# A change to a kernel

A Trainium2 kernel in raw Bass. Each change is traced through the code before it is run; then its result is given, and at the end why.

## The inputs

The reference program's inputs, by name, type and shape:

~~~text
L0_attn_a_x: float32 [1, 2048, 128]
L0_attn_a_w_attn: float32 [384, 128]
L0_attn_a_b_attn: float32 [384]
L0_attn_a_w_proj: float32 [128, 128]
L0_attn_a_b_proj: float32 [128]
L0_attn_b_q_w: float32 [128, 128]
L0_attn_b_q_b: float32 [128]
L0_attn_b_k_w: float32 [128, 128]
L0_attn_b_k_b: float32 [128]
L0_attn_b_v_w: float32 [128, 128]
L0_attn_b_v_b: float32 [128]
L0_attn_b_o_w: float32 [128, 128]
L0_attn_b_o_b: float32 [128]
L0_attn_b_qn_scale: float32 [128]
L0_attn_b_kn_scale: float32 [128]
L0_ffn_router_w: float32 [16, 128]
L0_ffn_correction_bias: float32 [16]
L0_ffn_gate_w: float32 [16, 128, 32]
L0_ffn_up_w: float32 [16, 128, 32]
L0_ffn_down_w: float32 [16, 32, 128]
L0_ffn_shared_gate_w: float32 [256, 128]
L0_ffn_shared_up_w: float32 [256, 128]
L0_ffn_shared_down_w: float32 [128, 256]
L1_attn_a_qkv: float32 [128, 3, 16, 64]
L1_attn_a_out_w: float32 [16, 64, 128]
L1_attn_a_rpe_bias: float32 [16, 256]
L1_attn_b_Wq: float32 [128, 128]
L1_attn_b_bq: float32 [128]
L1_attn_b_Wk: float32 [128, 128]
L1_attn_b_bk: float32 [128]
L1_attn_b_Wv: float32 [128, 128]
L1_attn_b_bv: float32 [128]
L1_attn_b_Wo: float32 [128, 128]
L1_attn_b_bo: float32 [128]
L1_ffn_Wg: float32 [128, 8]
L1_ffn_W1: float32 [8, 128, 512]
L1_ffn_b1: float32 [8, 512]
L1_ffn_W2: float32 [8, 512, 128]
L1_ffn_b2: float32 [8, 128]
~~~

## The kernel

This version passes the check below. Parts that the changes do not touch are left out, as marked.

~~~python
from contextlib import ExitStack
import numpy as np
import concourse.bass as bass
from concourse import mybir
F32 = mybir.dt.float32
BF16 = mybir.dt.bfloat16
I32 = mybir.dt.int32
U16 = mybir.dt.uint16
ALU = mybir.AluOpType
ACT = mybir.ActivationFunctionType
AX = mybir.AxisListType
T = 2048
NT = 16
# ... lines 14 to 19 left out
    def wait_ge(self, sem, value):
        if value > self.seen.get(sem.name, 0):
            self.e.wait_ge(sem, value)
            self.seen[sem.name] = value
class Ring:
    def __init__(self, size):
        self.size, self.head, self.live, self.at, self.over = size, 0, [], {}, {}
    def place(self, u, n):
        at = self.head if self.head + n <= self.size else 0
# ... lines 29 to 31 left out
        self.at[u], self.head = at, at + n
class TileOrder:
    def __init__(self, units, tiles, extras, space, bias):
        self.units, self.steps, self.no, self.kinds = units, [], {}, {}
        self.slot, self.before = {}, {}
        self.scored, self.turned = Ring(space[0]), Ring(space[1])
# ... lines 38 to 50 left out
        at = {"score": 0, "turn": 0, "close": 0, "shift": 0}
# ... lines 52 to 105 left out
        while True:
# ... lines 107 to 113 left out
            if kind == "score":
# ... lines 115 to 117 left out
                W = min(1024, 128 * (units[u][0] + 1) - 1024 * i)
# ... lines 119 to 194 left out
class GroupOrder:
    def __init__(self, units, pieces, extras, rings, space, prefer):
        self.units, self.steps, self.no, self.kinds = units, [], {}, {}
        self.slot, self.before = {}, {}
        self.evict, taken = {}, {"scalar": 0, "vector": 0}
        self.ring, self.ring_before, ring_of = {}, {}, []
        self.at = Ring(space)
# ... lines 202 to 210 left out
        last, at = None, {"score": 0, "turn": 0, "pv": 0, "mix": 0}
# ... lines 212 to 258 left out
        while at["mix"] < n:
# ... lines 260 to 271 left out
            if kind in ("score", "extra"):
# ... lines 273 to 276 left out
                if kind == "score":
                    u, i = step[1], step[3]
                    lo, hi = pieces(units[u][1])[i]
# ... lines 280 to 334 left out
def build(nc, a, out, stages):
    ctx = ExitStack()
    with ctx:
        A = ctx.enter_context(nc.sbuf_tensor("arena", [128, 53200], F32))
        PS = ctx.enter_context(nc.psum_tensor("ps", [128, 4096], F32))
        scr = {n: nc.dram_tensor(f"scr_{n}", [3, 128, T], BF16, kind="Internal").ap() for n in "qk"}
        by_head = {n: nc.dram_tensor(f"by_head_{n}", [16, k, 8, T], BF16, kind="Internal").ap() for n, k in (("q", 3), ("k", 5))}
# ... lines 342 to 344 left out
        def sem(name):
            return ctx.enter_context(nc.semaphore(name))
        def reg(at, n):
            return A[:, at:at + n]
        X = reg(0, 2048)
        HT = reg(2048, 2048)
        CST = reg(4096, 656)
        IDN, ONE, LST, BLK, PRE = (CST[:, 128 * i:128 * i + 128] for i in range(5))
        DEL = CST[:, 640:656]
        SM = reg(4880, 752)
        D0 = 5632
        def bank(b, n=512, o=0):
            return PS[:, 512 * b + o:512 * b + o + n]
        def tile(r, t):
            return r[:, 128 * t:128 * t + 128]
        def cols(r, c, n=512):
            return r[:, n * c:n * c + n]
# ... lines 362 to 364 left out
        x_ready = sem("x_ready")
        d_rpe, d_far, d_skew, d_skew_row, rpe_built = sem("d_rpe"), sem("d_far"), sem("d_skew"), sem("d_skew_row"), sem("rpe_built")
        ln_stats, ln_var, ln_eps, ln_sqrt = sem("ln_stats"), sem("ln_var"), sem("ln_eps"), sem("ln_sqrt")
        ln_rstd, ln_rows, ln_turned, ln_ht = sem("ln_rstd"), sem("ln_rows"), sem("ln_turned"), sem("ln_ht")
        qkv_made, qkv_biased = sem("qkv_made"), sem("qkv_biased")
        d_weights = sem("d_weights")
        stacked = [sem(f"stacked{i}") for i in range(7)]
# ... lines 372 to 402 stand in the diff
            e.dma_start(fend, CR[0:16, 129:130]).then_inc(d_far, 16)
# ... lines 404 to 407 left out
        def rpe_vector(e, w):
# ... lines 409 to 413 left out
            e.tensor_scalar(CU[0:16, 383:512], CU[0:16, 127:256], 0.0, CU[0:16, 382:383], ALU.mult, ALU.add).then_inc(rpe_built, 1)
            w.wait_ge(rpe_built, 3)
            e.tensor_copy(CR[0:16, :], CU[0:16, ::-1]).then_inc(rpe_built, 1)
        def start_sync(e, w):
            e.dma_start(by_tile(X), a["L0_attn_a_x"].rearrange("b (t p) c -> p (b t) c", p=128)).then_inc(d_x, 16)
# ... lines 419 to 427 left out
        def stage1():
            NF = [reg(D0 + 64 * t * (t + 1), 128 * (t + 1)) for t in range(NT)]
            AT = D0 + 17408
            space = (10112, 4992)
            ST = AT + sum(space)
            KS = reg(ST, 8192).bitcast(BF16)
            QS = [reg(ST + 8192 + 1024 * i, 1024).bitcast(BF16) for i in range(3)]
# ... lines 435 to 445 left out
            turned, evicted = sem("a_turned"), sem("a_evicted")
# ... lines 447 to 450 left out
            def qkv_sync(e, w):
# ... lines 452 to 465 left out
                for c in range(4):
                    for n, (_, j) in enumerate(terms):
                        at = 64 * (c % 2) + 8 * n
                        dst = KS[at:at + 8, :].rearrange("p (h c x) -> p h c x", h=16, c=2)[:, :, c // 2, :]
                        e.dma_start(dst, scr["k"][j].rearrange("(h d) x -> d h x", h=16)[:, :, 512 * c:512 * c + 512]).then_inc(d_k, 16)
            def split(e, w, n):
                i, j = n // 5, n % 5
                src = (k_t, q_t)[i] if j < 2 else rest
# ... lines 474 to 573 left out
            def sums_vector(e, w):
                w.wait_ge(evicted, 8)
                e.memset(cacc, 0.0).then_inc(f_carry, 1)
                for t in range(NT):
                    W = 128 * (t + 1)
# ... lines 579 to 603 left out
            def search_vector(e, w):
# ... lines 605 to 611 left out
                def settle(k, i):
                    lo, hi = edges(i)
# ... lines 614 to 650 left out
            def search_tensor(e, w):
# ... lines 652 to 654 left out
                for n, (k, i, t) in enumerate(counts):
                    W = 128 * (t + 1)
# ... lines 657 to 682 left out
            tiles = [t for x in pairs for t in x]
# ... lines 684 to 696 left out
            divided, flipped, added, placed = sem("a_divided"), sem("a_flipped"), sem("a_added"), sem("a_placed")
# ... lines 698 to 722 left out
            def scored_block(u, g):
                W = 128 * (units[u][0] + 1)
# ... lines 725 to 751 left out
            def attend_sync(e, w):
                for r, t in enumerate(tiles):
# ... lines 754 to 756 left out
                    for n, (i, _) in enumerate(terms):
                        for half in range(2):
                            at = 64 * half + 8 * n
                            dst = QS[r % 3][at:at + 8, :].rearrange("p (h x) -> p h x", h=16)
# ... lines 761 to 859 left out
            def attend_scalar(e, w):
                w.wait_ge(d_skew, 16)
                for step in plan.steps:
# ... lines 863 to 868 left out
                    if kind == "turn":
# ... lines 870 to 874 left out
                        W = 128 * blocks(units[u][0], kc)
                        src = PS[:, 512 * b:512 * b + 1024].rearrange("p (h x) -> p h x", h=2)[:, :, 0:W]
# ... lines 877 to 896 left out
            def attend_vector(e, w):
# ... lines 898 to 906 left out
                for step in plan.steps:
                    kind, u = step[:2]
                    if kind == "score":
                        g, i = step[2:]
                        t, k = units[u][0], plan.no[step]
                        lo, hi = 1024 * i, min(1024 * (i + 1), 128 * (t + 1))
# ... lines 913 to 986 left out
            def gpsimd(e, w):
                qkv_gpsimd(e, w)
# ... lines 989 to 996 stand in the diff
            RW = reg(o, 16); o += 16
            CB = reg(o, 16); o += 16
            HR = reg(o, 2048); o += 2048
            H = reg(o, 12288); o += 12288
# ... lines 1001 to 1003 left out
            EXP = [reg(o + 2048 * i, 2048) for i in range(4)]; o += 8192
            hv = H.rearrange("p (m n) -> p m n", m=6)
            v3 = lambda x: x.rearrange("p (t e) -> p t e", t=NT)
            sm = SM[:, 160:176]
# ... lines 1008 to 1010 left out
            ln = stage - 1
            def sync(e, w):
                w.wait_ge(x_ready, stage - 1)
                e.dma_start(W12, a["moe_w1"]).then_inc(moe["d_w"], 16)
                e.dma_start(WD.rearrange("p (k c) -> p k c", k=6), a["moe_w2"].rearrange("k p c -> p k c")).then_inc(moe["d_w"], 16)
                e.dma_start(RW, a["router_wT"]).then_inc(moe["d_w"], 16)
# ... lines 1017 to 1053 stand in the diff
                    w.wait_ge(moe["made"], 48 * r + 2 * k + 1)
# ... lines 1055 to 1060 stand in the diff
                    ins.then_inc(moe["routed"], 1)
                    done[0] += 1
# ... lines 1063 to 1070 left out
                w.wait_ge(moe["scored"], r + 1)
                step(e.tensor_tensor(v3(sb), v3(sco), CB.unsqueeze(1).to_broadcast([128, NT, 16]), ALU.add))
                yield
                for dst, x, y, op in ((h64(hi1), s4[:, :, 0], s4[:, :, 1], ALU.max), (h64(lo1), s4[:, :, 0], s4[:, :, 1], ALU.min),
# ... lines 1075 to 1078 left out
                    w.wait_ge(moe["routed"], done[0])
                    step(e.tensor_tensor(dst, x, y, op))
# ... lines 1081 to 1121 left out
                step(e.tensor_reduce(sm, v3(t1), AX.X, ALU.add))
                yield
                w.wait_ge(moe["routed"], done[0])
                step(e.tensor_scalar(sm, sm, 1e-20, None, ALU.add))
                yield
                w.wait_ge(moe["routed"], done[0])
                step(e.reciprocal(sm, sm))
                yield
                w.wait_ge(moe["routed"], done[0])
                step(e.tensor_tensor(v3(cmb), v3(t1), sm.unsqueeze(2).to_broadcast([128, NT, 16]), ALU.mult))
                assert done[0] == N_ROUTE * (r + 1), done
            def vector(e, w):
                w.wait_ge(x_ready, stage - 1)
                layernorm_vector(e, w, ln, HR)
                w.wait_ge(moe["d_w"], 64 * (r + 1))
                router = route(e, w)
                for k, (m_, c) in enumerate(pairs):
                    w.wait_ge(moe["made"], 48 * r + 2 * k + 2)
                    w.wait_ge(moe["gated"], 24 * r + k + 1)
                    e.tensor_tensor(hv[:, m_, 512 * c:512 * c + 512], bank((2 * k + 1) % 4), SG[k % 4], ALU.mult).then_inc(moe["hidden"], 1)
                    for _ in range(7):
# ... lines 1143 to 1159 stand in the diff
                    e.tensor_scalar(EXP[m_].rearrange("p (t e h) -> p t e h", t=NT, e=4),
                                    v3(cmb)[:, :, 4 * m_:4 * m_ + 4].unsqueeze(3).to_broadcast([128, NT, 4, 32]),
                                    1.0, 1.0, ALU.mult, ALU.mult).then_inc(moe["spread"], 1)
            return {"sync": sync, "tensor": tensor, "vector": vector, "scalar": scalar, "gpsimd": gpsimd}
        def stage3():
            hi = D0 + 30240
            VP = reg(hi, 8192); hi += 8192
            COT, SIT = reg(hi, 2048), reg(hi + 2048, 2048); hi += 4096
            W = reg(hi, 640); hi += 640
# ... lines 1169 to 1175 stand in the diff
            SK = [[reg(S[gr] + 2048 + 1024 * hp, 1024).bitcast(BF16) for hp in range(2)] for gr in range(4)]
            RS = 10
            o = D0 + 16384
            PTR = [reg(o + 1024 * i, 1024) for i in range(RS)]; o += 1024 * RS
            TMP = [reg(o, 512), reg(o + 512, 512)]; o += 1024
            ON = reg(o, 2048); o += 2048
            assert o <= D0 + 30240
            QT, KT = reg(S[3], 2048), reg(S[3] + 2048, 2048)
            splits = [("k", KT, 0, S[2], 2048), ("q", QT[:, 0:1024], 0, S[0], 1024), ("q", QT[:, 1024:2048], 1024, S[0] + 1536, 1024)]
# ... lines 1185 to 1193 stand in the diff
            scores, weighed, pv_made, ended, back, halves, placed = (sem("b_scores"), sem("b_weighed"), sem("b_pv_made"), sem("b_ended"), sem("b_back"),
                                                                    sem("b_halves"), sem("b_placed"))
# ... lines 1196 to 1200 left out
            extra = {4: [("more", 4)], 7: [("more", 5)], 41: [("more", 6)], 45: [("more", 7)],
# ... lines 1202 to 1219 left out
                    slabs.append(s)
            slab = {x: n for n, x in enumerate(slabs)}
# ... lines 1222 to 1228 stand in the diff
                e.dma_start(VB, a["L0_attn_b_v_b"].unsqueeze(0).to_broadcast([128, 128])).then_inc(d_w, 16)
                e.dma_start(XB, a["L0_attn_b_o_b"].unsqueeze(0).to_broadcast([128, 128])).then_inc(d_w, 16)
# ... lines 1231 to 1239 left out
                def load_q(gr, qh, landed):
                    x = slice(1024 * qh, 1024 * qh + 1024)
                    for g in range(4):
                        h, r = 4 * g + gr, 64 * (g % 2)
                        src = by_head["q"][h].rearrange("j d x -> (j d) x")
                        e.dma_start(SQ[gr][g // 2][r:r + 48, x], src[:, x].unsqueeze(0).to_broadcast([2, 24, 1024])).then_inc(landed, 16)
                        e.dma_start(SQ[gr][g // 2][r + 48:r + 64, x], src[0:16, x]).then_inc(landed, 16)
                def load_k(gr, landed):
                    for g in range(4):
                        h, r = 4 * g + gr, 64 * (g % 2)
                        src = bass.AP(by_head["k"].tensor, h * 40 * T + 8 * T, [[8 * T, 2], [T, 24], [1, T]])
                        e.dma_start(SK[gr][g // 2][r:r + 48, :], src).then_inc(landed, 16)
                        e.dma_start(SK[gr][g // 2][r + 48:r + 64, :], by_head["k"][h, 0:2].rearrange("j d x -> (j d) x")).then_inc(landed, 16)
                w.wait_ge(x_ready, 2)
# ... lines 1254 to 1266 left out
                    load_q(gr, 1, stacked[0 if gr == 0 else 3 + gr])
            def parts(s, j):
# ... lines 1269 to 1278 stand in the diff
                    w.wait_ge(weighed, 2 * x[1] + x[2] + 1)
                else:
                    by, k = {"more": (read, 2 * x[1] + 2), "back": (placed, x[1] + 1), "on": (on_copied, x[1] + 1), "proj": (on_added, x[1] + 1)}[x[0]]
# ... lines 1282 to 1292 stand in the diff
                    w.wait_ge(ln_ht, 8 + c + 1)
# ... lines 1294 to 1308 stand in the diff
                        free(w, slab[s])
                        project(s[1])
                    if s[0] == "v":
                        c = s[1]
                        w.wait_ge(ln_ht, 8 + c + 1)
                        if c < 2:
                            w.wait_ge(read, 8)
                        else:
                            w.wait_ge(v_biased, 4 * c - 4)
                        for t in range(4 * c, 4 * c + 4):
                            m = e.matmul(bank(6 + c % 2, 128, 128 * (t % 4)), tile(HT, t), W[:, 512:640], start=True, stop=True)
                        m.then_inc(v_made, 1)
                    if s[0] == "score":
                        u, kt, c = halfs[s[1]]
                        gr, qh = units[u]
                        for hp in range(2):
                            n = slab["score", s[1], hp]
# ... lines 1326 to 1353 left out
                    if s[0] == "back":
# ... lines 1355 to 1357 left out
                        for t in range(8):
                            m = e.transpose(PS[:, at(n) + 128 * t:at(n) + 128 * t + 128], OS[:, 128 * t:128 * t + 128], IDN)
                        m.then_inc(back, 1)
                    if s[0] == "on":
                        n = slab[s]
                        w.wait_ge(placed, 4 + 4 * (s[1] // 2))
                        free(w, n)
                        for t in range(4):
                            m = e.transpose(PS[:, at(n) + 128 * t:at(n) + 128 * t + 128], tile(ON, 4 * s[1] + t), IDN)
                        m.then_inc(on_turned, 1)
                    if s[0] == "proj":
                        n = slab[s]
                        w.wait_ge(on_copied, s[1] + 1)
                        free(w, n)
                        for t in range(4):
                            m = e.matmul(PS[:, at(n) + 128 * t:at(n) + 128 * t + 128], tile(HT, 4 * s[1] + t), WG, start=True, stop=True)
                        m.then_inc(on_made, 1)
            def scalar(e, w):
# ... lines 1376 to 1388 stand in the diff
                    w.wait_ge(scores, k + 1)
                    if k >= RS:
                        w.wait_ge(pv_made, (k - RS) // 2 + 1)
# ... lines 1392 to 1417 stand in the diff
                    if n >= 2:
                        w.wait_ge(roped, n - 1)
                    e.scalar_tensor_tensor(cols((QT, KT)[i], c), PS[:, place_of(n):place_of(n) + 512], COLS[:, 2 + 2 * i:3 + 2 * i], cols(COT, c), ALU.add, ALU.mult).then_inc(read, 1)
                    e.scalar_tensor_tensor(TMP[n % 2], PS[:, place_of(n) + 512:place_of(n) + 1024], COLS[:, 3 + 2 * i:4 + 2 * i], cols(SIT, c), ALU.add, ALU.mult).then_inc(read, 1)
                def add_pairs(n):
                    i, c = chunks[n]
                    dst = cols((QT, KT)[i], c)
                    w.wait_ge(read, 2 * n + 2)
                    e.tensor_tensor(dst, dst, TMP[n % 2], ALU.add).then_inc(roped, 1)
                def split(s):
                    _, src, _, _, width = splits[s]
                    rest = HN[:, 0:width]
                    if s == 0:
                        w.wait_ge(roped, 6)
                        w.wait_ge(ln_turned, 12)
# ... lines 1433 to 1435 left out
                    e.tensor_copy(parts(s, 0), src).then_inc(part, 1)
                    w.wait_ge(part, 4 * s + 1)
                    e.tensor_tensor(rest, src, parts(s, 0), ALU.subtract).then_inc(part, 1)
# ... lines 1439 to 1442 left out
                def divide(u):
                    gr, qh = units[u]
                    n = slab["back", u]
                    rows = PS[:, at(n):at(n) + 1024].rearrange("p (t g w) -> p t g w", t=8, g=4)
                    w.wait_ge(back, u + 1)
                    e.tensor_scalar(RS8, rows[:, :, :, 8], 1e-8, None, ALU.add).then_inc(halves, 1)
                    w.wait_ge(halves, 2 * u + 1)
                    e.reciprocal(RS8, RS8).then_inc(halves, 1)
                    w.wait_ge(halves, 2 * u + 2)
                    e.tensor_tensor(on5[:, 8 * qh:8 * qh + 8, :, gr, :], rows[:, :, :, 0:8], RS8.unsqueeze(3).to_broadcast([128, 8, 4, 8]), ALU.mult).then_inc(placed, 1)
                def take_on(c):
                    n = slab["on", c]
                    w.wait_ge(on_turned, c + 1)
                    e.tensor_copy(cols(HT, c), PS[:, at(n):at(n) + 512]).then_inc(on_copied, 1)
                def add_on(c):
                    n = slab["proj", c]
                    w.wait_ge(on_made, c + 1)
                    return e.tensor_tensor(cols(X, c), cols(X, c), PS[:, at(n):at(n) + 512], ALU.add)
# ... lines 1461 to 1464 left out
                        f(n + 1)
# ... lines 1466 to 1472 stand in the diff
                    add_pairs(n)
                split(0)
                split(1)
                e.tensor_tensor(by_tile(X), by_tile(X), XB.unsqueeze(1).to_broadcast([128, NT, 128]), ALU.add)
                for u in range(8):
# ... lines 1478 to 1488 left out
                    for c in range(2):
# ... lines 1490 to 1492 left out
                        e.tensor_copy(cols(OS, c), bank(6 + c)).then_inc(ended, 1)
# ... lines 1494 to 1497 left out
                add_on(3).then_inc(x_ready, 1)
            def gpsimd(e, w):
                e.memset(VP, 1.0).then_inc(zeroed, 1)
            return {"sync": sync, "tensor": tensor, "vector": vector, "scalar": scalar, "gpsimd": gpsimd}
        def stage5():
# ... lines 1503 to 1509 left out
            AT = o; o += 12288
# ... lines 1511 to 1517 stand in the diff
            v_evicted = {"scalar": sem("c_v_evicted_s"), "vector": sem("c_v_evicted_v")}
# ... lines 1519 to 1521 left out
            scores, biased, exped, turned = sem("c_scores"), sem("c_biased"), sem("c_exped"), sem("c_turned")
# ... lines 1523 to 1527 left out
            def pieces(t):
                W = 128 * (t + 1)
# ... lines 1530 to 1551 left out
            def sync(e, w):
# ... lines 1553 to 1559 left out
                for i in range(2):
                    rows = slice(64 * i, 64 * i + 64)
# ... lines 1562 to 1568 left out
            def free(w, step):
# ... lines 1570 to 1576 left out
                elif x[0] == "turn":
# ... lines 1578 to 1580 left out
                else:
                    k = plan.no[x]
                    if k % 4 < 2:
                        w.wait_ge(q_ready, 2 + 2 * (k // 4) + k % 4 + 1)
                    else:
# ... lines 1586 to 1596 stand in the diff
                def project(gr, k, o):
                    i, c = parts[k]
                    for q in range(2):
                        m = e.matmul(PS[:, o + 512 * q:o + 512 * q + 512], WV[:, 1024 * i + 128 * gr:1024 * i + 128 * gr + 128],
                                     HT[:, 1024 * c + 512 * q:1024 * c + 512 * q + 512], start=True, stop=True)
                    m.then_inc(projected, 1)
                w.wait_ge(v_evicted["scalar"], 16)
                w.wait_ge(v_evicted["vector"], 16)
                for k in range(4):
                    if k >= 2:
                        w.wait_ge(q_ready, k - 1)
                    project(0, k, 1024 * (k % 2))
                for step in plan.steps:
                    kind, u = step[:2]
                    gr, t = units[u] if u < len(units) else (None, None)
                    if kind == "score":
                        lo, hi = pieces(t)[step[3]]
# ... lines 1614 to 1623 left out
                    if kind == "turn":
# ... lines 1625 to 1629 left out
                        for g in range(2):
                            block = slot(u, t, g)
                            for b in range(nb):
                                for half in range(2):
                                    rows = slice(64 * half, 64 * half + 64)
# ... lines 1635 to 1657 left out
            def evict(e, w, u, kc, by):
                for half in range(2):
                    if plan.evict[u, kc, half][0] != by:
                        continue
                    w.wait_ge(turned, plan.count(("turn", u, kc)))
# ... lines 1663 to 1665 left out
                    W = 128 * min(4, units[u][1] + 1 - 4 * kc)
                    o = base(("turn", u, kc)) + 512 * half
                    dst, src = halves(plan.ring[u, kc])[:, half, 0:W], PS[:, o:o + W]
                    if by == "scalar":
                        e.copy(dst, src).then_inc(evicted_by["scalar"], 1)
                    else:
                        e.tensor_copy(dst, src).then_inc(evicted_by["vector"], 1)
            def take_q(e, w, gr, c, o):
# ... lines 1674 to 1676 left out
                e.tensor_scalar(QK5[gr % 2][0][:, 1024 * c:1024 * c + 1024], PS[:, o:o + 1024], 0.125, None, ALU.mult).then_inc(q_ready, 1)
            def take_k(e, w, gr, c, o):
                w.wait_ge(projected, 4 * gr + 2 + c + 1)
                if gr >= 2:
                    w.wait_ge(scores, 2 * last_score(16 * (gr - 1) - 1))
# ... lines 1682 to 1688 stand in the diff
                for c in range(2):
                    take_k(e, w, 0, c, 1024 * c)
                for step in plan.steps:
# ... lines 1692 to 1695 left out
                    if kind == "exp":
# ... lines 1697 to 1703 left out
                        e.activation(block, block, ACT.Exp, bias=mxs[:, col:col + 1], scale=-1.0, accum_out=sums(u)[:, g:g + 1]).then_inc(exped, 1)
                    if kind == "turn":
                        evict(e, w, *step[1:], "scalar")
                    if kind == "keep":
                        w.wait_ge(pv_made, plan.last_pv(u))
                        if u >= 2:
                            w.wait_ge(mixed, u - 1)
# ... lines 1711 to 1717 stand in the diff
                    e.tensor_copy(V[:, 512 * n:512 * n + 512], bank(n % 4)).then_inc(v_evicted["vector"], 1)
                for c in range(2):
                    take_q(e, w, 0, c, 1024 * c)
                w.wait_ge(v_made, 2 * NT)
                for i in range(2):
                    e.memset(WO[64 - 64 * i:128 - 64 * i, i, :], 0.0).then_inc(zeroed, 1)
                for step in plan.steps:
                    kind, u = step[:2]
                    gr, t = units[u] if u < len(units) else (None, None)
                    if kind == "score":
                        i = step[3]
                        ps = pieces(t)
                        lo, hi = ps[i]
                        for g in range(2):
# ... lines 1732 to 1736 left out
                            if over is not None:
                                w.wait_ge(turned, plan.last_turn(over))
# ... lines 1739 to 1779 left out
        def stage_ec(r, stage):
# ... lines 1781 to 1789 left out
            HR = reg(o, 2048); o += 2048
# ... lines 1791 to 1813 left out
            ln = stage - 1
# ... lines 1815 to 1837 left out
            def tensor(e, w):
# ... lines 1839 to 1847 left out
                def hidden(n):
# ... lines 1849 to 1961 left out
            def vector(e, w):
# ... lines 1963 to 2063 left out
                def scale(x):
                    w.wait_ge(ec["down"], f0 + x + 1)
                    w.wait_ge(ec["ready"], 4 * (f0 + x) + 4)
                    w.wait_ge(ec["scaled"], 2 * (f0 + x))
                    e.tensor_tensor(by_list(TY), by_list(bank(3 + x % 2)), tile(B2, x + 2).unsqueeze(1).to_broadcast([128, 4, 128]), ALU.add).then_inc(ec["scaled"], 1)
                    w.wait_ge(ec["scaled"], 2 * (f0 + x) + 1)
                    if f0 + x >= 2:
                        w.wait_ge(ec["d_added"], 64 * (f0 + x - 1))
                    e.tensor_tensor(by_list(Y[x % 2]), by_list(TY), GT[:, 4 * x:4 * x + 4].unsqueeze(2).to_broadcast([128, 4, 128]), ALU.mult).then_inc(ec["scaled"], 1)
# ... lines 2073 to 2134 left out
        def stage7():
# ... lines 2136 to 2140 left out
            HR = reg(o, 2048); o += 2048
# ... lines 2142 to 2144 left out
            d_w, made, biased = d_weights, sem("f7_made"), sem("f7_biased")
# ... lines 2146 to 2182 left out
            def vector(e, w):
# ... lines 2184 to 2201 left out
                e.tensor_tensor_reduce(M, K, V, 1.0, 0.0, ALU.mult, ALU.add, kv).then_inc(normed, 1)
                e.tensor_reduce(ks, K, AX.X, ALU.add).then_inc(normed, 1)
                w.wait_ge(normed, 2)
                e.tensor_scalar(V, Q, ks, 1e-6, ALU.mult, ALU.add).then_inc(normed, 1)
                w.wait_ge(normed, 3)
                e.reciprocal(V, V).then_inc(normed, 1)
                w.wait_ge(normed, 4)
                e.scalar_tensor_tensor(Q, Q, kv, V, ALU.mult, ALU.mult).then_inc(normed, 1)
                for c in range(4):
                    w.wait_ge(mixed, c + 1)
                    e.tensor_tensor(by_four(cols(G, c)), by_four(bank(c)), BO.unsqueeze(1).to_broadcast([128, 4, 128]), ALU.add).then_inc(outed, 1)
                    w.wait_ge(gelu, c + 1)
                    x = e.tensor_tensor(cols(X, c), cols(X, c), cols(G, c), ALU.add)
                x.then_inc(x_ready, 1)
# ... lines 2216 to 2222 stand in the diff
            w.wait_ge(x_ready, len(stages))
            e.dma_start(out.rearrange("b (t p) c -> p (b t) c", p=128), by_tile(X)).then_inc(d_out, 16)
# ... lines 2225 to 2258 left out
def constants():
# ... lines 2260 to 2264 left out
    inv = (1.0 / np.float32(10000.0) ** (np.arange(0, 8, 2, dtype=np.float32) / np.float32(8))).astype(np.float32)
# ... lines 2266 to 2303 left out
~~~

## The check

Each version is built for the chip and then run in the instruction-level simulator with its race detector on. The run must end, and the outputs must be finite and agree with the reference within bounds. A version can fail by a data race, a semaphore race, a deadlock, NaN or inf, wrong values, a read of memory that it has not written, or a refusal by the build. The simulator fills memory that was never written with NaN and refuses most reads of bytes that still belong to an earlier tile.

## Change 1, to the kernel above

~~~diff
--- before.py
+++ after.py
@@ -372,31 +372,70 @@
         ln_st = SM[:, 0:96].rearrange("p (t s) -> p t s", t=NT)
         ln_mv = SM[:, 96:128].rearrange("p (t s) -> p t s", t=NT)
         ln_sd, ln_rs = SM[:, 128:144], SM[:, 144:160]
-        def layernorm_vector(e, w, r, rows):
-            for t in range(NT):
+        LN_HEAD = SM[:, 192:224].rearrange("p (a t) -> p a t", a=2)
+        LN_ROOT = SM[:, 272:304].rearrange("p (a t) -> p a t", a=2)
+        LN_REC = SM[:, 304:336].rearrange("p (a t) -> p a t", a=2)
+        LN_INV = SM[:, 256:272]
+        rms, rms_rec = sem("b_rms"), sem("b_rms_rec")
+        ROWS3, ROWS5 = reg(50216, 2048), reg(42512, 2048)
+        def norm_moments(e, w, r, c):
+            tiles, four = range(4 * c, 4 * c + 4), slice(4 * c, 4 * c + 4)
+            for t in tiles:
                 e.bn_stats(ln_st[:, t, :], tile(X, t)).then_inc(ln_stats, 1)
-            for t in range(NT):
+            for t in tiles:
                 w.wait_ge(ln_stats, 16 * r + t + 1)
                 e.bn_aggr(ln_mv[:, t, :], ln_st[:, t, :]).then_inc(ln_var, 1)
-            w.wait_ge(ln_var, 16 * r + 16)
-            e.tensor_scalar(ln_sd, ln_mv[:, :, 1], 1e-5, None, ALU.add).then_inc(ln_eps, 1)
-            w.wait_ge(ln_sqrt, r + 1)
-            e.reciprocal(ln_rs, ln_sd).then_inc(ln_rstd, 1)
-            w.wait_ge(ln_rstd, r + 1)
-            for t in range(NT):
+            w.wait_ge(ln_var, 16 * r + 4 * c + 4)
+            if r != 2:
+                e.tensor_scalar(ln_sd[:, four], ln_mv[:, four, 1], 1e-5, None, ALU.add).then_inc(ln_eps, 1)
+                return
+            e.tensor_scalar(LN_HEAD[:, 0, four], ln_mv[:, four, 1], 1e-5, None, ALU.add).then_inc(rms, 1)
+            w.wait_ge(rms, 3 * c + 1)
+            e.reciprocal(LN_INV[:, four], LN_HEAD[:, 0, four]).then_inc(rms, 1)
+            w.wait_ge(rms, 3 * c + 2)
+            e.tensor_tensor(LN_HEAD[:, 1, four], LN_INV[:, four], ln_mv[:, four, 1], ALU.mult).then_inc(rms, 1)
+            w.wait_ge(rms, 3 * c + 3)
+            e.tensor_scalar(LN_HEAD[:, 1, four], LN_HEAD[:, 1, four], 1e-8, None, ALU.add).then_inc(ln_eps, 1)
+        def norm_rows(e, w, r, c, rows):
+            four = slice(4 * c, 4 * c + 4)
+            w.wait_ge(ln_sqrt, 4 * r + c + 1)
+            if r != 2:
+                e.reciprocal(ln_rs[:, four], ln_sd[:, four]).then_inc(ln_rstd, 1)
+            else:
+                e.reciprocal(LN_REC[:, :, four], LN_ROOT[:, :, four]).then_inc(rms_rec, 1)
+                w.wait_ge(rms_rec, c + 1)
+                e.tensor_tensor(ln_rs[:, four], LN_REC[:, 0, four], LN_REC[:, 1, four], ALU.mult).then_inc(ln_rstd, 1)
+            w.wait_ge(ln_rstd, 4 * r + c + 1)
+            for t in range(4 * c, 4 * c + 4):
                 e.tensor_scalar(tile(rows, t), tile(X, t), ln_mv[:, t, 0:1], ln_rs[:, t:t + 1], ALU.subtract, ALU.mult).then_inc(ln_rows, 1)
-        def layernorm_scalar(e, w, r):
-            w.wait_ge(ln_eps, r + 1)
-            e.activation(ln_sd, ln_sd, ACT.Sqrt).then_inc(ln_sqrt, 1)
+        def norm_root(e, w, r, c):
+            four = slice(4 * c, 4 * c + 4)
+            w.wait_ge(ln_eps, 4 * r + c + 1)
+            src, dst = (LN_HEAD[:, :, four], LN_ROOT[:, :, four]) if r == 2 else (ln_sd[:, four], ln_sd[:, four])
+            e.activation(dst, src, ACT.Sqrt).then_inc(ln_sqrt, 1)
+        def norm_turn(e, w, r, c, rows, b):
+            for t in range(4 * c, 4 * c + 4):
+                w.wait_ge(ln_rows, 16 * r + t + 1)
+                m = e.transpose(bank(b, 128, 128 * (t % 4)), tile(rows, t), IDN)
+            m.then_inc(ln_turned, 1)
+        def norm_take(e, w, r, c, b):
+            w.wait_ge(ln_turned, 4 * r + c + 1)
+            e.copy(cols(HT, c), bank(b)).then_inc(ln_ht, 1)
+        def layernorm_vector(e, w, r, rows):
+            norm_moments(e, w, r, 0)
             for c in range(4):
-                w.wait_ge(ln_turned, 4 * r + c + 1)
-                e.copy(cols(HT, c), bank(c)).then_inc(ln_ht, 1)
+                if c < 3:
+                    norm_moments(e, w, r, c + 1)
+                norm_rows(e, w, r, c, rows)
+        def layernorm_scalar(e, w, r, b=0):
+            norm_root(e, w, r, 0)
+            for c in range(4):
+                if c < 3:
+                    norm_root(e, w, r, c + 1)
+                norm_take(e, w, r, c, b + c)
         def layernorm_tensor(e, w, r, rows):
-            for t in range(NT):
-                w.wait_ge(ln_rows, 16 * r + t + 1)
-                m = e.transpose(bank(t // 4, 128, 128 * (t % 4)), tile(rows, t), IDN)
-                if t % 4 == 3:
-                    m.then_inc(ln_turned, 1)
+            for c in range(4):
+                norm_turn(e, w, r, c, rows, c)
         def rpe_sync(e, w):
             e.dma_start(RP[0:16, :], a["L1_attn_a_rpe_bias"]).then_inc(d_rpe, 16)
             w.wait_ge(rpe_built, 4)
@@ -989,8 +1028,8 @@
                 sums_gpsimd(e, w)
                 attend_gpsimd(e, w)
             return {"sync": sync, "tensor": tensor, "vector": vector, "scalar": scalar, "gpsimd": gpsimd}
-        moe = {n: sem(f"m_{n}") for n in ("d_w", "logits", "scored", "routed", "made", "gated", "hidden", "spread", "turned", "scaled", "summed")}
-        def stage_moe(r, stage):
+        moe = {n: sem(f"m_{n}") for n in ("d_w", "logits", "scored", "routed", "made", "gated", "hidden", "spread", "turned", "scaled", "summed", "added")}
+        def stage_moe(r, stage, next_rows):
             o = D0
             W12 = reg(o, 1536); o += 1536
             WD = reg(o, 768); o += 768
@@ -1017,37 +1056,59 @@
                 e.dma_start(CB, a["L0_ffn_correction_bias"].unsqueeze(0).to_broadcast([128, 16])).then_inc(moe["d_w"], 16)
             def tensor(e, w):
                 w.wait_ge(x_ready, stage - 1)
-                layernorm_tensor(e, w, ln, HR)
+                norm_turn(e, w, ln, 0, HR, 4)
                 w.wait_ge(moe["d_w"], 64 * (r + 1))
-                for t in range(NT):
-                    w.wait_ge(ln_ht, 4 * ln + t // 4 + 1)
-                    m = e.matmul(bank(4, 16, 16 * t), tile(HT, t), RW, start=True, stop=True)
-                m.then_inc(moe["logits"], 1)
+                shared = [(t, m_) for t in range(NT) for m_ in (4, 5)]
                 for k, (m_, c) in enumerate(pairs):
+                    w.wait_ge(ln_ht, 4 * ln + c + 1)
                     for half in range(2):
                         b = (2 * k + half) % 4
                         if k >= 2:
                             w.wait_ge(moe["gated" if half == 0 else "hidden"], 24 * r + k - 1)
                         e.matmul(bank(b), tile(W12, m_ + 6 * half), cols(HT, c), start=True, stop=True).then_inc(moe["made"], 1)
-                n = 0
-                for c in range(4):
+                    if k == 0:
+                        norm_turn(e, w, ln, 1, HR, 5)
+                    if k == 1:
+                        norm_turn(e, w, ln, 2, HR, 6)
+                        norm_turn(e, w, ln, 3, HR, 7)
+                        w.wait_ge(ln_ht, 4 * ln + 4)
+                        for t in range(NT):
+                            m = e.matmul(bank(4, 16, 16 * t), tile(HT, t), RW, start=True, stop=True)
+                        m.then_inc(moe["logits"], 1)
+                    if k >= 8:
+                        t = k - 8
+                        w.wait_ge(moe["scored"], r + 1)
+                        w.wait_ge(moe["hidden"], 24 * r + 4 + t // 4 + 1)
+                        for m_ in (4, 5):
+                            e.matmul(bank(4 + t // 4, 128, 128 * (t % 4)), hv[:, m_, 128 * t:128 * t + 128], tile(WD, m_), start=(t % 4 == 0 and m_ == 4), stop=False)
+                def turn(c):
                     for m_ in range(4):
+                        n = 4 * c + m_
                         w.wait_ge(moe["spread"], 4 * r + m_ + 1)
-                        if n >= 3:
-                            w.wait_ge(moe["scaled"], 16 * r + n - 2)
+                        w.wait_ge(moe["hidden"], 24 * r + 24)
+                        if c:
+                            w.wait_ge(moe["scaled"], 16 * r + n - 3)
                         for t in range(4 * c, 4 * c + 4):
-                            m = e.transpose(bank(5 + n % 3, 128, 128 * (t % 4)), tile(EXP[m_], t), IDN)
+                            m = e.transpose(bank(m_, 128, 128 * (t % 4)), tile(EXP[m_], t), IDN)
                         m.then_inc(moe["turned"], 1)
-                        n += 1
-                    w.wait_ge(moe["hidden"], 24 * r + 24)
+                def routed(c):
                     w.wait_ge(moe["scaled"], 16 * r + 4 * c + 4)
                     for t in range(4 * c, 4 * c + 4):
-                        for m_ in range(6):
-                            m = e.matmul(bank(c, 128, 128 * (t % 4)), hv[:, m_, 128 * t:128 * t + 128], tile(WD, m_), start=(m_ == 0), stop=(m_ == 5))
+                        for m_ in range(4):
+                            m = e.matmul(bank(4 + c, 128, 128 * (t % 4)), hv[:, m_, 128 * t:128 * t + 128], tile(WD, m_), start=False, stop=(t % 4 == 3 and m_ == 3))
                     m.then_inc(moe["summed"], 1)
+                turn(0)
+                for c in range(4):
+                    if c < 3:
+                        turn(c + 1)
+                    if c == 3:
+                        norm_turn(e, w, stage, 0, next_rows, 4)
+                    routed(c)
+                for c in (1, 2):
+                    norm_turn(e, w, stage, c, next_rows, 4 + c)
             def scalar(e, w):
                 w.wait_ge(x_ready, stage - 1)
-                layernorm_scalar(e, w, ln)
+                layernorm_scalar(e, w, ln, 4)
                 w.wait_ge(moe["logits"], r + 1)
                 e.activation(sco, bank(4, 256), ACT.Sigmoid).then_inc(moe["scored"], 1)
                 for k, (m_, c) in enumerate(pairs):
@@ -1055,6 +1116,13 @@
                     if k >= 4:
                         w.wait_ge(moe["hidden"], 24 * r + k - 3)
                     e.activation(SG[k % 4], bank(2 * k % 4), ACT.Silu).then_inc(moe["gated"], 1)
+                w.wait_ge(moe["made"], 48 * r + 48)
+                norm_root(e, w, stage, 0)
+                norm_root(e, w, stage, 1)
+                norm_take(e, w, stage, 0, 4)
+                norm_root(e, w, stage, 2)
+                norm_take(e, w, stage, 1, 5)
+                norm_take(e, w, stage, 2, 6)
             def route(e, w):
                 done = [N_ROUTE * r]
                 def step(ins):
@@ -1143,17 +1211,32 @@
                         next(router, None)
                 for _ in router:
                     pass
-                n = 0
-                for c in range(4):
+                def scale(c):
                     for m_ in range(4):
                         dst = hv[:, m_, 512 * c:512 * c + 512]
-                        w.wait_ge(moe["turned"], 16 * r + n + 1)
+                        w.wait_ge(moe["turned"], 16 * r + 4 * c + m_ + 1)
                         w.wait_ge(moe["hidden"], 24 * r + 24)
-                        e.tensor_tensor(dst, dst, bank(5 + n % 3), ALU.mult).then_inc(moe["scaled"], 1)
-                        n += 1
+                        e.tensor_tensor(dst, dst, bank(m_), ALU.mult).then_inc(moe["scaled"], 1)
+                def add(c):
                     w.wait_ge(moe["summed"], 4 * r + c + 1)
-                    v = e.tensor_tensor(cols(X, c), cols(X, c), bank(c), ALU.add)
-                v.then_inc(x_ready, 1)
+                    v = e.tensor_tensor(cols(X, c), cols(X, c), bank(4 + c), ALU.add)
+                    if c == 3:
+                        v.then_inc(x_ready, 1)
+                        return
+                    v.then_inc(moe["added"], 1)
+                    w.wait_ge(moe["added"], 3 * r + c + 1)
+                    norm_moments(e, w, stage, c)
+                scale(0)
+                scale(1)
+                add(0)
+                scale(2)
+                norm_rows(e, w, stage, 0, next_rows)
+                add(1)
+                scale(3)
+                norm_rows(e, w, stage, 1, next_rows)
+                add(2)
+                norm_rows(e, w, stage, 2, next_rows)
+                add(3)
             def gpsimd(e, w):
                 w.wait_ge(moe["routed"], N_ROUTE * (r + 1))
                 for m_ in range(4):
@@ -1169,7 +1252,8 @@
             WG, VB, XB = (reg(hi + 128 * i, 128) for i in range(3)); hi += 384
             COLS = reg(hi, 6); hi += 8
             OS = reg(hi, 1024); hi += 1024
-            HN = reg(hi, 2048); hi += 2048
+            HN = ROWS3
+            assert hi == 50216; hi += 2048
             assert hi <= 52608
             S = [D0 + 4096 * gr for gr in range(4)]
             SQ = [[reg(S[gr] + 1024 * hp, 1024).bitcast(BF16) for hp in range(2)] for gr in range(4)]
@@ -1185,9 +1269,8 @@
             vp4 = VP.rearrange("p (t h w) -> p t h w", t=NT, h=16)
             on5 = ON.rearrange("p (t g r w) -> p t g r w", t=NT, g=4, r=4)
             RS8 = SM[:, 224:256].rearrange("p (t g) -> p t g", t=8)
-            ve, ms, inv = SM[:, 160:176], SM[:, 176:192], SM[:, 256:272]
-            root, rec, fac, warm = SM[:, 272:304], SM[:, 304:336], SM[:, 336:352], SM[:, 352:353]
-            d_w, rms, w_scaled, zeroed = d_weights, sem("b_rms"), sem("b_w_scaled"), sem("b_zeroed")
+            warm = SM[:, 352:353]
+            d_w, w_scaled, zeroed = d_weights, sem("b_w_scaled"), sem("b_zeroed")
             made, read, roped = sem("b_made"), sem("b_read"), sem("b_roped")
             v_made, v_biased = sem("b_v_made"), sem("b_v_biased")
             part, kept = sem("b_part"), sem("b_kept")
@@ -1222,7 +1305,7 @@
             def at(n):
                 return 1024 * (n % 3)
             def place_of(n):
-                return (2048, 3072)[n % 2] if n < 4 else at(slab["more", n])
+                return 1024 * n if n < 4 else at(slab["more", n])
             def sync(e, w):
                 e.dma_start(W, a["s3_wT"]).then_inc(d_w, 16)
                 e.dma_start(WG, a["s3_oT"]).then_inc(d_w, 16)
@@ -1269,10 +1352,7 @@
                 return reg(splits[s][3] + splits[s][4] // 2 * j, splits[s][4] // 2).bitcast(BF16)
             def free(w, n):
                 if n < 3:
-                    if n < 2:
-                        w.wait_ge(ln_ht, 12)
-                    else:
-                        w.wait_ge(read, 6)
+                    w.wait_ge(read, 2 * n + 2)
                     return
                 x = slabs[n - 3]
                 if x[0] == "score":
@@ -1282,11 +1362,6 @@
                     w.wait_ge(by, k)
             def tensor(e, w):
                 w.wait_ge(x_ready, 2)
-                def turn_rows(c):
-                    for t in range(4 * c, 4 * c + 4):
-                        w.wait_ge(ln_rows, 32 + t + 1)
-                        m = e.transpose(bank(c, 128, 128 * (t % 4)), tile(HN, t), IDN)
-                    m.then_inc(ln_turned, 1)
                 def project(n):
                     i, c = chunks[n]
                     w.wait_ge(w_scaled, 2)
@@ -1294,15 +1369,10 @@
                     for j in range(2):
                         m = e.matmul(PS[:, place_of(n) + 512 * j:place_of(n) + 512 * j + 512], W[:, 128 * (2 * i + j):128 * (2 * i + j) + 128], cols(HT, c), start=True, stop=True)
                     m.then_inc(made, 1)
-                turn_rows(0)
-                turn_rows(1)
-                project(0)
-                project(1)
-                turn_rows(2)
-                turn_rows(3)
-                w.wait_ge(read, 2)
-                project(2)
-                w.wait_ge(read, 4)
+                for n in range(3):
+                    project(n)
+                norm_turn(e, w, 2, 3, HN, 7)
+                w.wait_ge(ln_ht, 12)
                 project(3)
                 for s in steps:
                     if s[0] == "more":
@@ -1376,13 +1446,10 @@
                 w.wait_ge(d_w, 176)
                 for i in range(2):
                     e.activation(W[:, 256 * i:256 * i + 256], W[:, 256 * i:256 * i + 256], ACT.Copy, scale=COLS[:, i:i + 1]).then_inc(w_scaled, 1)
-                w.wait_ge(ln_eps, 3)
-                e.activation(root, SM[:, 160:192], ACT.Sqrt).then_inc(ln_sqrt, 1)
-                w.wait_ge(ln_sqrt, 3)
-                e.activation(warm, root[:, 0:1], ACT.Sigmoid)
-                for c in range(4):
-                    w.wait_ge(ln_turned, 8 + c + 1)
-                    e.copy(cols(HT, c), bank(c)).then_inc(ln_ht, 1)
+                norm_root(e, w, 2, 3)
+                w.wait_ge(ln_sqrt, 12)
+                e.activation(warm, LN_ROOT[:, 0, 0:1], ACT.Sigmoid)
+                norm_take(e, w, 2, 3, 7)
                 for k in range(512):
                     m, hp = divmod(k, 2)
                     n = slab["score", m, hp]
@@ -1392,26 +1459,8 @@
                     e.activation(PTR[k % RS], PS[:, at(n):at(n) + 1024], ACT.Sigmoid, scale=float(1 / np.sqrt(8.0))).then_inc(weighed, 1)
             def vector(e, w):
                 w.wait_ge(x_ready, 2)
-                for t in range(NT):
-                    e.bn_stats(ln_st[:, t, :], tile(X, t)).then_inc(ln_stats, 1)
-                for t in range(NT):
-                    w.wait_ge(ln_stats, 32 + t + 1)
-                    e.bn_aggr(ln_mv[:, t, :], ln_st[:, t, :]).then_inc(ln_var, 1)
-                w.wait_ge(ln_var, 48)
-                e.tensor_scalar(ve, ln_mv[:, :, 1], 1e-5, None, ALU.add).then_inc(rms, 1)
-                w.wait_ge(rms, 1)
-                e.reciprocal(inv, ve).then_inc(rms, 1)
-                w.wait_ge(rms, 2)
-                e.tensor_tensor(ms, inv, ln_mv[:, :, 1], ALU.mult).then_inc(rms, 1)
-                w.wait_ge(rms, 3)
-                e.tensor_scalar(ms, ms, 1e-8, None, ALU.add).then_inc(ln_eps, 1)
-                w.wait_ge(ln_sqrt, 3)
-                e.reciprocal(rec, root).then_inc(rms, 1)
-                w.wait_ge(rms, 4)
-                e.tensor_tensor(fac, rec[:, 0:16], rec[:, 16:32], ALU.mult).then_inc(ln_rstd, 1)
-                w.wait_ge(ln_rstd, 3)
-                for t in range(NT):
-                    e.tensor_scalar(tile(HN, t), tile(X, t), ln_mv[:, t, 0:1], fac[:, t:t + 1], ALU.subtract, ALU.mult).then_inc(ln_rows, 1)
+                norm_moments(e, w, 2, 3)
+                norm_rows(e, w, 2, 3, HN)
                 def turn_pairs(n):
                     i, c = chunks[n]
                     w.wait_ge(made, n + 1)
@@ -1466,7 +1515,7 @@
                 w.wait_ge(zeroed, 1)
                 for t in range(NT):
                     w.wait_ge(v_made, t // 4 + 1)
-                    e.scalar_tensor_tensor(vp4[:, t, :, 0:8], bank(6 + t // 4 % 2, 128, 128 * (t % 4)).rearrange("p (h w) -> p h w", h=16), root[:, 16 + t:17 + t],
+                    e.scalar_tensor_tensor(vp4[:, t, :, 0:8], bank(6 + t // 4 % 2, 128, 128 * (t % 4)).rearrange("p (h w) -> p h w", h=16), LN_ROOT[:, 1, t:t + 1],
                                            VB.rearrange("p (h w) -> p h w", h=16), ALU.mult, ALU.add).then_inc(v_biased, 1)
                 for n in (4, 5):
                     turn_pairs(n)
@@ -1511,7 +1560,8 @@
             PTR = o; o += 4096
             TMP = o; o += 256
             ACC = reg(o, 36); o += 36
-            HR = reg(PTR - 6144, 2048)
+            HR = ROWS5
+            assert AT <= 42512 and 44560 <= PTR
             assert o <= 53200, o
             mxs = SM[:, 160:288]
             d_w, d_out, zeroed, v_made = d_weights, sem("c_d_out"), sem("c_zeroed"), sem("c_v_made")
@@ -1586,11 +1636,11 @@
                         w.wait_ge(k_ready, 2 + 2 * (k // 4) + k % 4 - 1)
             def tensor(e, w):
                 w.wait_ge(x_ready, 4)
-                layernorm_tensor(e, w, 4, HR)
+                norm_turn(e, w, 4, 3, HR, 7)
                 w.wait_ge(d_w, 208)
                 for n in range(2 * NT):
                     t, c = divmod(n, 2)
-                    w.wait_ge(ln_ht, 16 + max(t // 4, min(n, 3)) + 1)
+                    w.wait_ge(ln_ht, 16 + t // 4 + 1)
                     if n >= 4:
                         w.wait_ge(v_evicted["vector" if n % 2 else "scalar"], n // 2 - 1)
                     e.matmul(bank(n % 4), tile(HT, t), WV[:, 2048 + 512 * c:2560 + 512 * c], start=True, stop=True).then_inc(v_made, 1)
@@ -1682,7 +1732,8 @@
                 e.copy(QK5[gr % 2][1][:, 1024 * c:1024 * c + 1024], PS[:, o:o + 1024]).then_inc(k_ready, 1)
             def scalar(e, w):
                 w.wait_ge(x_ready, 4)
-                layernorm_scalar(e, w, 4)
+                norm_root(e, w, 4, 3)
+                norm_take(e, w, 4, 3, 7)
                 for n in range(0, 2 * NT, 2):
                     w.wait_ge(v_made, n + 1)
                     e.copy(V[:, 512 * n:512 * n + 512], bank(n % 4)).then_inc(v_evicted["scalar"], 1)
@@ -1711,7 +1762,8 @@
                         e.copy(kept_sums(u), bank(6 + u % 2, 128)).then_inc(kept, 1)
             def vector(e, w):
                 w.wait_ge(x_ready, 4)
-                layernorm_vector(e, w, 4, HR)
+                norm_moments(e, w, 4, 3)
+                norm_rows(e, w, 4, 3, HR)
                 w.wait_ge(d_w, 208)
                 for n in range(1, 2 * NT, 2):
                     w.wait_ge(v_made, n + 1)
@@ -2216,7 +2268,7 @@
             def by_four(r):
                 return r.rearrange("p (t c) -> p t c", t=4)
             return {"sync": sync, "tensor": tensor, "vector": vector, "scalar": scalar}
-        table = {1: stage1, 2: lambda: stage_moe(0, 2), 3: stage3, 4: lambda: stage_moe(1, 4),
+        table = {1: stage1, 2: lambda: stage_moe(0, 2, ROWS3), 3: stage3, 4: lambda: stage_moe(1, 4, ROWS5),
                  5: stage5, 6: lambda: stage_ec(0, 6), 7: stage7, 8: lambda: stage_ec(1, 8)}
         programs = [start] + [table[s]() for s in stages]
         def ended(e, w):
~~~

### Trace

1. The hunks in order.
 - Shared helpers: the layernorm becomes `norm_moments`, `norm_rows`, `norm_root`, `norm_turn`, `norm_take`, per chunk of four tiles. `ln_eps`, `ln_sqrt`, `ln_rstd` now count 4 per norm. New SM slices `LN_HEAD`, `LN_ROOT`, `LN_REC`, `LN_INV`; `rms`, `rms_rec`; `ROWS3`, `ROWS5`.
 - `stage_moe`: new `added` semaphore and `next_rows`. Tensor: norm in banks 4-7, logits after pair 1, shared experts summed in banks 4-7 from k=8, EXP transposes in banks 0-3, next norm's chunks 0-2 turned. Scalar: roots and takes of the next norm. Vector: `scale`, `add`, `norm_rows` interleaved.
 - Stage 3: `HN = ROWS3`, `place_of(n) = 1024 * n`, `free` for n<3, only chunk 3 normed there, `LN_ROOT` in the V bias.
 - Stage 5: `HR = ROWS5`, chunk 3 only, a looser `ln_ht` wait.
 - Table: passes `ROWS3` and `ROWS5`.

2. Norm counts. Norm r raises `ln_sqrt`, `ln_eps`, `ln_rstd` to 4r+4; waits are `4 * r + c + 1`. Stage 2 runs r=1 (5..8), then r=2 chunks 0-2 (9..11); stage 3 adds chunk 3 (12). Stage 4 runs r=3 (13..16) then 17..19, stage 5 gives 20. `ln_stats` and `ln_var` are met in tile order, 16r+t+1. Each semaphore is incremented by one engine, in queue order. For r=2, `rms` gains 3 per chunk: waits 3c+1, 3c+2, 3c+3. `rms_rec` gains 1. No mismatch.

3. Is the ordinary norm free of a cycle? Vector: moments 0, moments 1, rows 0, moments 2, rows 1, and so on. Scalar: root 0, root 1, take 0, root 2, take 1. Rows 0 needs root 0, take 0 needs turn 0, root 2 needs moments 2 right after rows 0. No cycle. Slices of different chunks are disjoint. A same-engine read after write always has a wait, as the Trainium skill's VectorE page demands: `w.wait_ge(ln_rstd, 4 * r + c + 1)`, `w.wait_ge(rms_rec, c + 1)`.

4. SM overlap. `LN_HEAD` 192:224, `LN_INV` 256:272, `LN_ROOT` 272:304, `LN_REC` 304:336; `RS8` 224:256, `warm` 352, the router's `sm` 160:176. All disjoint. Stage 5's `mxs` 160:288 covers LN_HEAD and LN_INV, but r=2 is long over. The old `root[:, 16 + t]` equals `LN_ROOT[:, 1, t]`, and vector has passed the `ln_sqrt` waits of all four chunks before reading it.

5. Space. `hi` = 5632+30240 = 35872; +8192 = 44064; +4096 = 48160; +640 = 48800; +384 = 49184; +8 = 49192; +1024 = 50216. The new assertion holds; the rows end at 52264. Stage 3's prefetches land in W, WG and neighbours below 50216. `VP` is memset by gpsimd without an `x_ready` wait in the printed line and starts at 35872. ROWS5 is 42512..44560; old HR was `PTR - 6144`, so equality means PTR = 48656, and then o = 48656+4096+256+36 = 53044 ≤ 53200, which fits. AT+12288 is at most PTR, so AT ≤ 36368 in that case, and both assertions hold. The defining lines are left out.

6. Banks at the start of a MoE stage. Turns go to banks 4-7, and `layernorm_scalar(e, w, ln, 4)` takes them. Pair 0 uses banks 0,1, pair 1 banks 2,3. Logits overwrite bank 4 after `w.wait_ge(ln_ht, 4 * ln + 4)`. Scalar's Sigmoid follows its four takes. Pair 2 waits `gated` 1, which comes after Sigmoid, which needs only logits, issued after pair 1. No cycle if pair k=1 needs at most chunk 1 and k=0 chunk 0; `pairs` itself is left out.

7. Do the shared sums survive? At k=8..23, t=0..15, into bank 4+t//4. t=0 waits `scored`; banks 5-7 were freed by `ln_ht`. `start=(t % 4 == 0 and m_ == 4)` clears the bank's bits once. Tile t=1, m_=4 then finds clear bits in its columns and overwrites; m_=5 adds. The Trainium skill's PSUM page states this idiom: first flag only on the first matmul of the bank, later groups on disjoint columns. `routed` uses `start=False` and adds m_ 0..3. Nothing else starts in a bank of 4-7 between its shared and its routed matmuls: pairs and `turn` use 0-3, and norm_turn 0 goes into bank 4 only after routed 2. Sum = six terms per tile, with `stop` on the last matmul of the bank.

8. Were `hv` 4 and 5 written by then? The wait is `moe["hidden"]` ≥ 24r+4+t//4+1. For t=0 that is 5, for t=15 it is 8. It is right when the first eight pairs are the m_ 4 and 5 pairs, with chunk fastest. The order is on a left-out line; the turns after k==0 and k==1 agree with chunk fastest. This cannot be settled further from what is printed. `scale` alters only m_ 0..3, so shared rows stay intact.

9. The MoE tail. Tensor: turn 0, turn 1, routed 0, turn 2, routed 1, turn 3, routed 2, norm_turn 0, routed 3, norm_turn 1, norm_turn 2. Vector: scale 0, scale 1, add 0 + moments 0, scale 2, rows 0, add 1, scale 3, rows 1, add 2, rows 2, add 3. Turn with n=4 waits scaled 1, n=8 waits 5, n=15 waits 12: each is the read of the same bank four steps earlier. Add 0 needs routed 0, which needs scaled 4. Scale 3 needs turn 3, which needs scaled 9..12. Rows 2 needs root 2, behind take 0 on scalar; take 0 needs norm_turn 0, which needs rows 0 and stands after routed 2, whose scaled 12 is met. Routed 3 needs scaled 16, met before rows 1. No cycle.

10. Can norm_turn 0 into bank 4 hit add 0's read? Rows 0 follows add 0 on vector, and norm_turn waits for those `ln_rows`. The same holds for banks 5 and 6. X is reread only after `w.wait_ge(moe["added"], 3 * r + c + 1)`: 1..3 and 4..6. HT is overwritten by the takes only after `made` 48r+48, and logits were awaited earlier. Closed.

11. Stage 3. `project(0)` writes banks 0,1, last read by vector before `x_ready` 2. `project(2)` writes banks 4,5; with c=1 it waits `ln_ht` 10, so takes 0 and 1 are done. `norm_turn(e, w, 2, 3, HN, 7)` follows add 3's read, ordered by `x_ready`. `project(3)` writes 6,7 after `ln_ht` 12. `free` for n<3 waits `read` 2n+2, the two reads of the projection in exactly that pair of banks. V in banks 6,7 waits `read` 8. The chunk order is left out; project 0-2 needing c<3 fits `w.wait_ge(ln_ht, 12)` before project 3. The split reuses HN after `ln_turned` 12, which covers stage 2's turns too.

12. Stage 5. V matmuls use banks 0-3, last read by `scale` before `x_ready` 4; the turn uses bank 7. So dropping `min(n, 3)` loses no bank protection, and HT is covered by 16+t//4+1. Scalar's reads of banks 4-6 end before `ln_ht` 20, which the last V matmul waits for, and both `v_evicted` waits stand behind that.

13. Operands: `activation` and `reciprocal` on [128, 2, 4] slices of SBUF, copies of one bank, fp32 PSUM throughout. Legal. `shared` is unused and harmless.

14. No fault is found in the printed lines. The riskiest access is the shared-expert read of `hv[:, m_, ...]` at k=8, closed by `w.wait_ge(moe["hidden"], 24 * r + 4 + t // 4 + 1)` provided `pairs` begins with m_ 4 and 5. The waits written around it are consistent with that order, and the bank reuse closes everywhere. The forecast is a pass, with the unseen order as the main doubt.

Verdict before the run: it passes the check (chance of passing: 77 in 100).

### Result

The version passed the check. It also gave the right result on a Trainium2 chip.

## Why change 1 passed

A near version deadlocked:

~~~text
DeadlockException: Deadlock detected!
simulate(): machine quiescent with 46 timeline(s) still parked — deadlock:
  core 0 I-12049: parked on SemWait { wait: SyncWait { sync_type: semaphore, id: 115, ant_name: Some("ln_turned"), wait_mode: sem_ge_imm, wait_value: Some(8), wait_reg: None }, receive_overhead_ns: 8 }
  core 0 I-29644: parked on SemWait { wait: SyncWait { sync_type: semaphore, id: 134, ant_name: Some("m_gated"), wait_mode: sem_ge_imm, wait_value: Some(1), wait_reg: None }, receive_overhead_ns: 29 }
[cut]
~~~

From that version to this one:

~~~diff
--- before.py
+++ after.py
@@ -1067,7 +1067,10 @@
                             w.wait_ge(moe["gated" if half == 0 else "hidden"], 24 * r + k - 1)
                         e.matmul(bank(b), tile(W12, m_ + 6 * half), cols(HT, c), start=True, stop=True).then_inc(moe["made"], 1)
-                    if k < 3:
-                        norm_turn(e, w, ln, k + 1, HR, 5 + k)
-                    if k == 3:
+                    if k == 0:
+                        norm_turn(e, w, ln, 1, HR, 5)
+                    if k == 1:
+                        norm_turn(e, w, ln, 2, HR, 6)
+                        norm_turn(e, w, ln, 3, HR, 7)
+                        w.wait_ge(ln_ht, 4 * ln + 4)
                         for t in range(NT):
                             m = e.matmul(bank(4, 16, 16 * t), tile(HT, t), RW, start=True, stop=True)
@@ -1078,5 +1081,5 @@
                         w.wait_ge(moe["hidden"], 24 * r + 4 + t // 4 + 1)
                         for m_ in (4, 5):
-                            e.matmul(bank(4 + t // 4, 128, 128 * (t % 4)), hv[:, m_, 128 * t:128 * t + 128], tile(WD, m_), start=(m_ == 4), stop=False)
+                            e.matmul(bank(4 + t // 4, 128, 128 * (t % 4)), hv[:, m_, 128 * t:128 * t + 128], tile(WD, m_), start=(t % 4 == 0 and m_ == 4), stop=False)
                 def turn(c):
                     for m_ in range(4):
@@ -1093,5 +1096,5 @@
                     for t in range(4 * c, 4 * c + 4):
                         for m_ in range(4):
-                            m = e.matmul(bank(4 + c, 128, 128 * (t % 4)), hv[:, m_, 128 * t:128 * t + 128], tile(WD, m_), start=False, stop=(m_ == 3))
+                            m = e.matmul(bank(4 + c, 128, 128 * (t % 4)), hv[:, m_, 128 * t:128 * t + 128], tile(WD, m_), start=False, stop=(t % 4 == 3 and m_ == 3))
                     m.then_inc(moe["summed"], 1)
                 turn(0)
~~~

The fragile place is the head of the MoE stage, where the next turns sit between expert pairs. Scalar runs `layernorm_scalar(e, w, ln, 4)` to its fourth take, then waits for logits, applies the Sigmoid, and only then runs the Silu that raises `gated`. Tensor reaches `w.wait_ge(moe["gated" if half == 0 else "hidden"], 24 * r + k - 1)` at k=2. For r=0 it needs `gated` 1. So every turn and the logits must be issued before pair 2.

`if k == 1:` does this: it issues `norm_turn(e, w, ln, 2, HR, 6)` and `norm_turn(e, w, ln, 3, HR, 7)`, waits `ln_ht`, and issues the logits.

The near version had `norm_turn(e, w, ln, k + 1, HR, 5 + k)` under `if k < 3`, so the last turn stood after pair 2 and the logits after pair 3. With ln=1 the fourth take waits `ln_turned` 4+3+1 = 8, the value in the message; the other wait printed is `m_gated` 1. The message gives no engines. The code places the first on scalar. A wait for `gated` 1 stands both on tensor at pair 2 and on vector before its first `hidden` multiply, so the printed line may be either, but by the code tensor is stopped there too. Scalar and tensor each wait for something behind the other's wait.

That an engine does not pass its own blocked wait is taken from each engine having one instruction stream; the cycle is read from the code, and the two waits in the message fit it.

The trace in hindsight. The forecast was right. Step 6 decided it: "Pair 2 waits `gated` 1, which comes after Sigmoid, which needs only logits, issued after pair 1". The near run shows what happens when that fails. 

Step 14 ranked the `hv` read as riskiest, whereas the near run points to the order in step 6. Steps 6, 8 and 11 rested on left-out orders of `pairs` and `chunks`, and step 5 on an assumed equality for PTR. Step 5 also did not test ROWS3 and ROWS5 against the MoE buffers still in use; part of that layout is left out. The passing run leaves no failure from these doubts in the simulator, and the chip run gave right values.

To carry over. When a norm's turns are interleaved with matmuls that wait for the scalar engine's later work, list both queues in order and check that every turn which scalar awaits first is issued before the first matmul that waits for that later work.
